# A change to a kernel

A Trainium2 kernel in raw Bass. Each change is traced through the code before it is run; then its result is given, and at the end why.

## The inputs

From the reference program:

~~~python
kernel_name = 'mk_adaln_d1_jaxref_r8_86e2e6'
~~~

The reference program's inputs, by name, type and shape:

~~~text
L0_attn_x: float32 [8, 256, 128]
L0_attn_time_decay: float32 [128]
L0_attn_time_first: float32 [128]
L0_attn_time_shift: float32 [1, 1, 128]
L0_attn_Wk: float32 [128, 128]
L0_attn_Wv: float32 [128, 128]
L0_attn_Wr: float32 [128, 128]
L0_attn_Wck: float32 [128, 512]
L0_attn_Wcv: float32 [512, 128]
L0_attn_Wcr: float32 [128, 128]
L0_attn_ln1_g: float32 [128]
L0_attn_ln1_b: float32 [128]
L0_attn_ln2_g: float32 [128]
L0_attn_ln2_b: float32 [128]
L0_ffn_w_gate: float32 [128, 8]
L0_ffn_w1: float32 [8, 128, 256]
L0_ffn_w3: float32 [8, 128, 256]
L0_ffn_w2: float32 [8, 256, 128]
L0_c: float32 [8, 128]
L0_wmod: float32 [128, 768]
~~~

## The kernel

This version passes the check below. Parts that the changes do not touch are left out, as marked.

~~~python
from contextlib import ExitStack
import concourse.bass as bass
from concourse import mybir
F32 = mybir.dt.float32
I32 = mybir.dt.int32
U32 = mybir.dt.uint32
ALU = mybir.AluOpType
ACT = mybir.ActivationFunctionType
AX_X = mybir.AxisListType.X
RMAX = bass.bass_isa.ReduceOp.max
P = 128
LN_EPS = 1e-5
MIN_GATE = 0.25
PP_START = -1e38
R_CAP = 2.0 ** 60
K_SAFE = 12.0
W_SAFE = 16.0
class Steps:
    def __init__(self, sem, names):
        self.sem, self.per = sem, len(names)
        self.at = {n: i + 1 for i, n in enumerate(names)}
        self.now = 0
    def value(self, group, name):
        return group * self.per + self.at[name]
    def step(self, name):
        assert self.at[name] == self.now % self.per + 1, name
        self.now += 1
        return 1
def first(g):
    return isinstance(g, int) and g == 0
def adaln_rwkv_moe(nc, x, time_decay, time_first, time_shift, Wk, Wv, Wr, Wck, Wcv, Wcr,
                   ln1_g, ln1_b, ln2_g, ln2_b, w_gate, w1, w3, w2, c, wmod, out):
    B, T, C = x.shape
    E, _, HID = w1.shape
    assert C == P and P % B == 0
    TS = P // B
    NT = T // TS
    GT = 2
    NG = NT // GT
    GS = GT * TS
    GN = GT * P
    N = B * T
    QT = 4
    NQ = NT // QT
# ... lines 45 to 52 stand in the diff
        def pb(name):
            return ctx.enter_context(nc.psum_tensor(name, [P, 512], F32))
        def sem(name):
            return ctx.enter_context(nc.semaphore(name))
        def steps(name, names):
            return Steps(sem(name), names)
        X = sb("X", [P, NT, C])
        H = sb("H", [P, NT, C])
        HSh = sb("HSh", [P, B + N])
        K = sb("K", [P, N])
        V = sb("V", [P, N])
        SR = sb("SR", [P, N])
        Q = sb("Q", [P, N])
        YS = sb("YS", [P, N])
        H3T = sb("H3T", [P, N])
# ... lines 68 to 81 left out
        MOD = sb("MOD", [P, 6, C])
        GSG = sb("GSG", [P, 2, C])
        GAB = sb("GAB", [P, 2, C])
        VEC = sb("VEC", [P, 8])
        w_v, u_v, g1_v, b1_v, g2_v, b2_v, sh_v = (VEC[:, i:i + 1] for i in range(7))
        UE = sb("UE", [P, 2])
# ... lines 88 to 97 left out
        KM = sb("KM", [P, 6])
        KMM = sb("KMM", [P, 1])
        KMA = sb("KMA", [P, 1])
        FLAG = sb("FLAG", [P, 1], I32)
        REC = sb("REC", [P, GS + 1, 6, B])
        RQ, RG, RR_, RBB, RU, RINV = range(6)
        F1 = sb("F1", [P, GS, B])
        F2 = sb("F2", [P, GS, B])
        F2V = sb("F2V", [P, GS, B])
        E1 = sb("E1", [P, GS, B])
        E2 = sb("E2", [P, GS, B])
        EB = sb("EB", [P, GS, B])
        EAA = sb("EAA", [P, GS, B])
        E2V = sb("E2V", [P, GS, B])
        DEN = sb("DEN", [P, GS, B])
        NUM = sb("NUM", [P, GS, B])
        RDEN = sb("RDEN", [P, GS, B])
        YY = sb("YY", [P, GN])
        AA = sb("AA", [P, GS + 1, B])
        ATT = sb("ATT", [P, GN])
        X1 = sb("X1", [P, GT, C])
# ... lines 119 to 139 left out
        WE = sb("WE", [P, GT, E])
        SL = sb("SL", [P, 2, HM * GN])
        HT = sb("HT", [P, 2, HM, GN])
# ... lines 143 to 156 left out
        pH3 = [pb("pH3a"), pb("pH3b")]
        pY = pb("pY")
        pA, pB, pC = pb("pA"), pb("pB"), pb("pC")
        x_first, x_rest = sem("x_first"), sem("x_rest")
        vec_in, c_in, wmod_in, wkvr_in = sem("vec_in"), sem("c_in"), sem("wmod_in"), sem("wkvr_in")
        mix_in, w1_in, w3_in, w2_in = sem("mix_in"), sem("w1_in"), sem("w3_in"), sem("w2_in")
        stored = sem("stored")
        pool_const = steps("pool_const", ["zero", "ident", "rest"])
        mod_act = steps("mod_act", ["silu", "ct"])
        mod_pe = steps("mod_pe", ["ct", "mod"])
        mod_dve = steps("mod_dve", ["copy0", "copy1", "ca", "cb", "sign", "abs", "size", "gate"])
        ln_dve = steps("ln_dve", [("st", n) for n in range(QT)] + [("ag", n) for n in range(QT)] + ["eps"]
                       + [("n", n) for n in range(QT)] + ["scaled", "h"]
                       + [("st2", n) for n in range(QT)] + [("ag2", n) for n in range(QT)] + ["eps2"]
                       + [("n2", n) for n in range(QT)])
        ln_pool = steps("ln_pool", ["rs", "rs2"])
# ... lines 173 to 185 stand in the diff
                                "t1", "xa", ("st3", 0), ("st3", 1), ("ag3", 0), ("ag3", 1), "eps3",
                                ("n3", 0), ("n3", 1),
                                "lg", ("mx", 0), ("mx", 1), ("ix", 0), ("ix", 1), "df", "ixf", "p1", "p2",
                                ("w", 0, 0), ("w", 0, 1), ("w", 1, 0), ("w", 1, 1), "wt"])
        a_pool = steps("a_pool", ["rs", "xg", "xr", "rs3", "hc", "h3"])
        a_act = steps("a_act", ["carry", "hs2", "rr", "re0", "sq0", "re1", "sq1", "h3s", "h3t", "th"])
        e_order = ["h0", "h1", "y0"] + [f"{n}{e + d}" for e in range(1, E - 1) for n, d in (("h", 1), ("y", 0))] \
            + [f"y{E - 1}"]
# ... lines 194 to 200 stand in the diff
        x_tok = x.rearrange("b (j s) c -> s b j c", s=TS)
        out_tok = out.rearrange("b (j s) c -> s b j c", s=TS)
        def row(v):
            return v.rearrange("(p o) -> p o", o=1)
        def cols(g, n=GN):
            return bass.ds(g * n, n)
# ... lines 207 to 212 left out
        def _(sp):
            for n in range(QT):
                sp.dma_start(X[:, n, :], x_tok[:, :, n, :]).then_inc(x_first, 16)
# ... lines 216 to 230 left out
        def _(pool):
            pool.memset(zero[:], 0.0).then_inc(pool_const.sem, pool_const.step("zero"))
            pool.wait_ge(pool_const.sem, pool_const.value(0, "zero"))
            pool.affine_select(out=ident[:], in_=zero[:], compare_op=ALU.not_equal, fill=1.0, base=0,
                                               pattern=[[-1, P]], channel_multiplier=1).then_inc(pool_const.sem, pool_const.step("ident"))
# ... lines 236 to 238 left out
            pool.memset(NHALF[:], -0.5).then_inc(pool_const.sem, pool_const.step("rest"))
            pool.wait_ge(pool_const.sem, pool_const.value(0, "rest"))
            def first_stage(q):
                for k, (eps, rs) in enumerate((("eps", "rs"), ("eps2", "rs2"))):
                    pool.wait_ge(ln_dve.sem, ln_dve.value(q, eps))
                    pool.tensor_tensor(RS[:, k, :], VE[:, k, :], NHALF[:], ALU.pow).then_inc(ln_pool.sem, ln_pool.step(rs))
            first_stage(0)
            with pool.Fori(1, NQ) as q:
                first_stage(q)
            pool.wait_ge(dk_dve.sem, dk_dve.value(0, "max"))
# ... lines 249 to 255 stand in the diff
                pool.tensor_tensor(DEN[:], EB[:], E2[:], ALU.add).then_inc(y_pool.sem, y_pool.step("den"))
            def a_ln2(g):
                pool.wait_ge(a_dve.sem, a_dve.value(g, "eps"))
                pool.tensor_tensor(RS[:, 0, 0:GT], VE[:, 0, 0:GT], NHALF[:, 0:GT], ALU.pow).then_inc(a_pool.sem, a_pool.step("rs"))
            def a_residual(g):
                pool.wait_ge(a_dve.sem, a_dve.value(g, "xa"))
                pool.tensor_tensor(XG[:], XA[:], gate_rows(0), ALU.mult).then_inc(a_pool.sem, a_pool.step("xg"))
                pool.wait_ge(a_pool.sem, a_pool.value(g, "xg"))
                pool.tensor_tensor(X[:, ranks(g), :], XG[:], X[:, ranks(g), :], ALU.add).then_inc(a_pool.sem, a_pool.step("xr"))
            def a_ln3(g):
                pool.wait_ge(a_dve.sem, a_dve.value(g, "eps3"))
# ... lines 267 to 274 left out
            def accumulate(g, e):
# ... lines 276 to 280 left out
                else:
                    pool.wait_ge(e_pool.sem, e_pool.value(g, f"a{e - 1}"))
                    pool.tensor_tensor(ACC[:], ACC[:], YW[:, e % 2], ALU.add).then_inc(e_pool.sem, e_pool.step(f"a{e}"))
            def finish(g):
                pool.wait_ge(e_pool.sem, e_pool.value(g, f"a{E - 1}"))
                pool.tensor_tensor(OG[:], ACC[:], gate_rows(1), ALU.mult).then_inc(e_pool.sem, e_pool.step("og"))
# ... lines 287 to 289 left out
                pool.tensor_tensor(OUT[:], OG[:], X[:, ranks(g), :], ALU.add).then_inc(e_pool.sem, e_pool.step("out"))
# ... lines 291 to 294 left out
            def turn(ya, e_g):
                if ya is not None:
                    y_part(ya)
                for e in range(E):
# ... lines 299 to 311 stand in the diff
                    finish(e_g)
            turn(0, None)
            turn(1, 0)
            with pool.Fori(1, NG - 1) as g:
# ... lines 316 to 318 left out
        def _(act):
# ... lines 320 to 329 left out
            act.wait_ge(mod_pe.sem, mod_pe.value(0, "ct"))
            act.copy(CT[:], pB[:, 0:P]).then_inc(mod_act.sem, mod_act.step("ct"))
            act.wait_ge(vec_in, 16 * 7)
            act.wait_ge(pool_const.sem, pool_const.value(0, "zero"))
            act.activation(HSh[:, 0:B], zero[:, 0:B], ACT.Identity, bias=sh_v).then_inc(shift_set, 1)
            def first_stage(q):
                act.wait_ge(ln_pe.sem, ln_pe.value(q, "t"))
                act.activation(HSh[:, bass.ds(q * QN + B, QN)], pA[:], ACT.Identity, bias=b1_v,
                                           scale=g1_v).then_inc(ln_act.sem, ln_act.step("hs"))
                act.wait_ge(ln_pe.sem, ln_pe.value(q, "k"))
                act.activation(H3T[:, cols(q, QN)], pH1[0][:], ACT.Abs).then_inc(ln_act.sem, ln_act.step("abs_k"))
                act.copy(K[:, cols(q, QN)], pH1[0][:]).then_inc(ln_act.sem, ln_act.step("k"))
                act.wait_ge(ln_pe.sem, ln_pe.value(q, "v"))
                act.copy(V[:, cols(q, QN)], pH3[0][:]).then_inc(ln_act.sem, ln_act.step("v"))
# ... lines 344 to 355 stand in the diff
                with act.Fori(0, T) as t:
                    act.wait_ge(slow_dve, t * 17 + 7)
                    act.activation(sE[:], sD[:], ACT.Exp).then_inc(slow_act, 1)
                    act.wait_ge(slow_dve, t * 17 + 16)
                    act.activation(sL[:], sBB[:], ACT.Ln).then_inc(slow_act, 1)
            def a_hs2(g):
                if not first(g):
                    act.wait_ge(a_pe.sem, a_pe.value(g - 1, "kk1"))
                    act.copy(HS2[:, 0:B], HS2[:, GN:GN + B]).then_inc(a_act.sem, a_act.step("carry"))
                    act.wait_ge(a_act.sem, a_act.value(g, "carry"))
                else:
                    act.activation(HS2[:, 0:B], zero[:, 0:B], ACT.Identity, bias=sh_v) \
                        .then_inc(a_act.sem, a_act.step("carry"))
                act.wait_ge(a_pe.sem, a_pe.value(g, "t_x2"))
                act.activation(HS2[:, B:B + GN], pA[:, 0:GN], ACT.Identity, bias=b2_v, scale=g2_v).then_inc(a_act.sem, a_act.step("hs2"))
            def a_mix(g):
                act.wait_ge(a_pe.sem, a_pe.value(g, "rr"))
                act.activation(RRT[:], pA[:, 0:GN], ACT.Tanh, scale=0.5).then_inc(a_act.sem, a_act.step("rr"))
# ... lines 374 to 380 left out
            def a_h3(g):
                act.wait_ge(a_pe.sem, a_pe.value(g, "t_h3"))
                act.copy(H3S[:], pB[:, 0:GN]).then_inc(a_act.sem, a_act.step("h3s"))
                act.copy(H3T[:, cols(g)], pB[:, 0:GN]).then_inc(a_act.sem, a_act.step("h3t"))
            def a_gate(g):
                act.wait_ge(a_dve.sem, a_dve.value(g, "df"))
# ... lines 387 to 395 stand in the diff
                if e >= 2:
                    act.wait_ge(e_pool.sem, e_pool.value(g, f"a{max(e - 2, 1)}"))
                elif not first(g):
                    act.wait_ge(e_pool.sem, e_pool.value(g - 1, f"a{E - 2 + e}"))
                act.wait_ge(e_pe.sem, e_pe.value(g, f"y{e}"))
                if e == 0:
                    act.wait_ge(e_dve.sem, e_dve.value(g, "we"))
                for t in range(GT):
                    act.activation(YW[:, e % 2, t], pY[:, t * C:(t + 1) * C], ACT.Copy,
                                              scale=WE[:, t, e:e + 1]).then_inc(e_act.sem, e_act.step(f"w{e}.{t}"))
            def turn(ya, e_g):
                if e_g is not None:
                    silu(e_g, 0)
                for e in range(E):
                    if e_g is not None:
                        if e + 1 < E:
# ... lines 412 to 424 stand in the diff
            with act.Fori(1, NG - 1) as g:
                turn(g + 1, g)
            turn(None, NG - 1)
        @block.vector
        def _(dve):
            def wait_apart(semaphore, value):
# ... lines 431 to 451 stand in the diff
                def one(t, n):
# ... lines 453 to 505 stand in the diff
            dve.memset(REC[:, 0, RBB, :], 1.0).then_inc(wkv_start.sem, wkv_start.step("bb"))
# ... lines 507 to 607 stand in the diff
                    dve.wait_ge(a_pool.sem, a_pool.value(g - 1, "hc"))
# ... lines 609 to 682 stand in the diff
                dve.memset(sPP[:], PP_START)
                dve.memset(sAA[:], 0.0)
                dve.memset(sBB[:], 1.0).then_inc(slow_copy, 1)
                dve.wait_ge(slow_copy, 1)
                dve.sem_clear(slow_copy)
                with dve.Fori(0, T) as t:
# ... lines 689 to 712 left out
                    link(dve.tensor_tensor(sT[:, 6], sT[:, 4], sE[:, 1], ALU.add))
                    link(dve.reciprocal(sT[:, 7], sT[:, 6]))
                    link(dve.tensor_tensor(YS[:, cols(t, B)], sT[:, 0], sT[:, 7], ALU.mult))
                    link(dve.tensor_tensor(sBB[:], sT[:, 5], sE[:, 3], ALU.add))
# ... lines 717 to 724 stand in the diff
                general_path()
            turn(1, 0, None)
            turn(2, 1, 0)
            with dve.Fori(1, NG - 2) as g:
# ... lines 729 to 732 left out
        def _(pe):
            pe.wait_ge(pool_const.sem, pool_const.value(0, "ident"))
            pe.wait_ge(mod_act.sem, mod_act.value(0, "silu"))
            pe.transpose(pB[:, 0:P], CS[:], ident[:]).then_inc(mod_pe.sem, mod_pe.step("ct"))
# ... lines 737 to 739 left out
            pe.matmul(pY[:, 0:256], CT[:], WMOD[:, 512:768], start=True, stop=True).then_inc(mod_pe.sem, mod_pe.step("mod"))
            pe.wait_ge(wkvr_in, 48)
            pe.wait_ge(shift_set, 1)
            def first_stage(q):
                if not first(q):
                    pe.wait_ge(ln_act.sem, ln_act.value(q - 1, "r"))
                for n in range(QT):
                    pe.wait_ge(ln_dve.sem, ln_dve.value(q, ("n2", n)))
                    ins = pe.transpose(pA[:, n * P:(n + 1) * P], HN[:, n, :], ident[:])
                ins.then_inc(ln_pe.sem, ln_pe.step("t"))
                pe.wait_ge(ln_act.sem, ln_act.value(q, "hs"))
                for w, p, name in ((WK, pH1[0], "k"), (WV, pH3[0], "v"), (WR, pH1[1], "r")):
                    pe.matmul(p[:], w[:], HSh[:, cols(q, QN)], start=True, stop=True).then_inc(ln_pe.sem, ln_pe.step(name))
# ... lines 753 to 758 left out
            pe.wait_ge(mod_dve.sem, mod_dve.value(0, "copy1"))
# ... lines 760 to 767 left out
                pe.wait_ge(y_dve.sem, y_dve.value(g, "att"))
                to_tokens(g, lambda n: ATT[:, n * P:(n + 1) * P], pA, "t_att")
            def a_x2(g):
                pe.wait_ge(a_dve.sem, a_dve.value(g, ("n", GT - 1)))
                to_tokens(g, lambda n: X2N[:, n, :], pA, "t_x2")
# ... lines 773 to 797 left out
            def a_logits(g):
                pe.wait_ge(a_act.sem, a_act.value(g, "h3s"))
                for n in range(GT):
                    ins = pe.matmul(pC[:, n * E:(n + 1) * E], H3S[:, n * P:(n + 1) * P], WG[:], start=True, stop=True)
                ins.then_inc(a_pe.sem, a_pe.step("logits"))
            def hidden(g, e):
# ... lines 804 to 819 stand in the diff
                    pe.wait_ge(e_act.sem, e_act.value(g - 1, f"w{E - 1}.{GT - 1}"))
                for n in range(GT):
                    for m in range(HM):
# ... lines 823 to 825 left out
            def turn(ya, e_g):
                if e_g is not None:
                    hidden(e_g, 0)
                for e in range(E):
                    if e_g is not None:
                        if e + 1 < E:
# ... lines 832 to 848 stand in the diff
            with pe.Fori(1, NG - 1) as g:
                turn(g + 1, g)
# ... lines 851 to 873 left out
~~~

## The check

Each version is built for the chip and then run in the instruction-level simulator with its race detector on. The run must end, and the outputs must be finite and agree with the reference within bounds. A version can fail by a data race, a semaphore race, a deadlock, NaN or inf, wrong values, a read of memory that it has not written, or a refusal by the build. The simulator fills memory that was never written with NaN and refuses most reads of bytes that still belong to an earlier tile.

## Change 1, to the kernel above

~~~diff
--- before.py
+++ after.py
@@ -45,8 +45,7 @@
     QN = QT * P
     FM = Wck.shape[1] // P
     HM = HID // P
-    STEPS_OF_SLOT = [0, 5, 5, 5, 5, 4, 4, 4]
-    assert sum(STEPS_OF_SLOT) == GS and len(STEPS_OF_SLOT) == E
+    RP = 4
     with ExitStack() as ctx:
         def sb(name, shape, dt=F32):
             return ctx.enter_context(nc.sbuf_tensor(name, shape, dt))
@@ -173,13 +172,13 @@
         ln_pe = steps("ln_pe", ["t", "k", "v", "r"])
         ln_act = steps("ln_act", ["hs", "abs_k", "k", "v", "r"])
         shift_set = sem("shift_set")
-        dk_dve = steps("dk_dve", ["dk", "clip", "km", "wu", "um", "max", "flag"])
-        q_act = steps("q_act", ["u", "iu", "q"])
+        dk_dve = steps("dk_dve", ["dk0", "clip0", "dk", "clip", "km", "wu", "um", "max", "flag"])
+        q_act = steps("q_act", ["u", "iu", "q0", "q"])
         kmax_all = sem("kmax_all")
         wkv = steps("wkv", ["q", "carry"] + [(n, s) for s in range(GS) for n in ("rb", "u", "inv", "g")])
         wkv_start = steps("wkv_start", ["z", "g", "bb", "inv", "aa"])
-        y_dve = steps("y_dve", ["f1", "f2", "f2v"] + [("aa", b) for b in range(B)]
-                      + ["e1", "e2", "eb", "ea", "carry", "num", "rden", "y", "att"])
+        y_dve = steps("y_dve", ["f1", "f2", "e1", "e2", "eb", "f2v"] + [("aa", b) for b in range(B)]
+                      + ["ea", "carry", "num"] + [("rden", i) for i in range(RP)] + ["y", "att"])
         y_pool = steps("y_pool", ["e2v", "den"])
         a_pe = steps("a_pe", ["t_att", "t_x2", "rr", "kk0", "kk1", "kv", "t_h3", "logits"])
         a_dve = steps("a_dve", ["x1", ("st", 0), ("st", 1), ("ag", 0), ("ag", 1), "eps", ("n", 0), ("n", 1),
@@ -194,7 +193,7 @@
         e_pe = steps("e_pe", e_order)
         act_order = [n for o in e_order for n in ([f"s{o[1:]}"] if o[0] == "h" else [f"w{o[1:]}.{t}" for t in range(GT)])]
         e_act = steps("e_act", act_order)
-        e_dve = steps("e_dve", ["we"] + [f"m{e}" for e in range(E)])
+        e_dve = steps("e_dve", ["we"] + [f"m{e}.{m}" for e in range(E) for m in range(HM)])
         e_pool = steps("e_pool", [f"a{e}" for e in range(1, E)] + ["og", "out"])
         passed = sem("passed")
         slow_dve, slow_act, slow_copy = sem("slow_dve"), sem("slow_act"), sem("slow_copy")
@@ -249,7 +248,7 @@
             pool.partition_all_reduce(KMA[:], KMM[:], P, RMAX).then_inc(kmax_all, 1)
             def y_part(g):
                 if not first(g):
-                    pool.wait_ge(y_dve.sem, y_dve.value(g - 1, "rden"))
+                    pool.wait_ge(y_dve.sem, y_dve.value(g - 1, ("rden", RP - 1)))
                 pool.wait_ge(y_dve.sem, y_dve.value(g, "e2"))
                 pool.tensor_tensor(E2V[:], E2[:], tile3(V[:, cols(g)]), ALU.mult).then_inc(y_pool.sem, y_pool.step("e2v"))
                 pool.wait_ge(y_dve.sem, y_dve.value(g, "eb"))
@@ -299,13 +298,12 @@
                     if e_g is not None and e >= 2:
                         accumulate(e_g, e - 1)
                     if ya is not None:
-                        if e == 1:
+                        if e == 2:
                             a_ln2(ya)
-                        if e == 4:
+                        if e == 6:
                             a_residual(ya)
-                        if e == 5:
                             a_ln3(ya)
-                        if e == 6:
+                        if e == 7:
                             a_h3(ya)
                 if e_g is not None:
                     accumulate(e_g, E - 1)
@@ -344,12 +342,14 @@
                 act.wait_ge(ln_pe.sem, ln_pe.value(q, "r"))
                 act.activation(SR[:, cols(q, QN)], pH1[1][:], ACT.Tanh, scale=0.5).then_inc(ln_act.sem, ln_act.step("r"))
             first_stage(0)
+            act.activation(UE[:, 0:1], u_v, ACT.Exp).then_inc(q_act.sem, q_act.step("u"))
+            act.activation(UE[:, 1:2], u_v, ACT.Exp, scale=-1.0).then_inc(q_act.sem, q_act.step("iu"))
+            act.wait_ge(dk_dve.sem, dk_dve.value(0, "clip0"))
+            act.activation(Q[:, 0:GN], YS[:, 0:GN], ACT.Exp, bias=w_v).then_inc(q_act.sem, q_act.step("q0"))
             with act.Fori(1, NQ) as q:
                 first_stage(q)
-            act.activation(UE[:, 0:1], u_v, ACT.Exp).then_inc(q_act.sem, q_act.step("u"))
-            act.activation(UE[:, 1:2], u_v, ACT.Exp, scale=-1.0).then_inc(q_act.sem, q_act.step("iu"))
             act.wait_ge(dk_dve.sem, dk_dve.value(0, "clip"))
-            act.activation(Q[:, 0:N - B], YS[:, 0:N - B], ACT.Exp, bias=w_v).then_inc(q_act.sem, q_act.step("q"))
+            act.activation(Q[:, GN:N - B], YS[:, GN:N - B], ACT.Exp, bias=w_v).then_inc(q_act.sem, q_act.step("q"))
             act.wait_ge(dk_dve.sem, dk_dve.value(0, "flag"))
             outside = act.value_load(FLAG[0:1, 0:1])
             with act.If(outside > 0):
@@ -387,9 +387,9 @@
                 act.activation(TH[:], DF[:], ACT.Tanh, scale=0.5).then_inc(a_act.sem, a_act.step("th"))
             def silu(g, e):
                 if e >= 2:
-                    act.wait_ge(e_dve.sem, e_dve.value(g, f"m{e - 2}"))
+                    act.wait_ge(e_dve.sem, e_dve.value(g, f"m{e - 2}.{HM - 1}"))
                 elif not first(g):
-                    act.wait_ge(e_dve.sem, e_dve.value(g - 1, f"m{E - 2 + e}"))
+                    act.wait_ge(e_dve.sem, e_dve.value(g - 1, f"m{E - 2 + e}.{HM - 1}"))
                 act.wait_ge(e_pe.sem, e_pe.value(g, f"h{e}"))
                 act.activation(SL[:, e % 2], pH1[e % 2][:], ACT.Silu).then_inc(e_act.sem, e_act.step(f"s{e}"))
             def weigh(g, e):
@@ -412,13 +412,12 @@
                             silu(e_g, e + 1)
                         weigh(e_g, e)
                     if ya is not None:
-                        if e == 2:
+                        if e == 3:
                             a_hs2(ya)
-                        if e == 3:
+                        if e == 4:
                             a_mix(ya)
-                        if e == 6:
+                        if e == 7:
                             a_h3(ya)
-                        if e == 7:
                             a_gate(ya)
             turn(0, None)
             turn(1, 0)
@@ -431,21 +430,21 @@
                 dve.wait_ge(semaphore, value)
                 if not isinstance(value, int):
                     dve.sem_inc(passed, 1)
-            dve.wait_ge(mod_pe.sem, mod_pe.value(0, "mod"))
-            mod2 = MOD[:].rearrange("p k c -> p (k c)")
-            dve.tensor_copy(mod2[:, 0:512], pH3[1][:]).then_inc(mod_dve.sem, mod_dve.step("copy0"))
-            dve.tensor_copy(mod2[:, 512:768], pY[:, 0:256]).then_inc(mod_dve.sem, mod_dve.step("copy1"))
-            dve.wait_ge(mod_dve.sem, mod_dve.value(0, "copy1"))
-            dve.tensor_scalar(MOD[:, 1, :], MOD[:, 1, :], 1.0, None, ALU.add).then_inc(mod_dve.sem, mod_dve.step("ca"))
-            dve.tensor_scalar(MOD[:, 4, :], MOD[:, 4, :], 1.0, None, ALU.add).then_inc(mod_dve.sem, mod_dve.step("cb"))
-            gates = MOD[:].rearrange("p (i k) c -> p i k c", i=2)[:, :, 2, :]
-            dve.tensor_scalar(GSG[:], gates, 0.0, 2.0, ALU.is_ge, ALU.mult).then_inc(mod_dve.sem, mod_dve.step("sign"))
-            dve.scalar_tensor_tensor(GAB[:], gates, -1.0, gates, ALU.mult, ALU.max).then_inc(mod_dve.sem, mod_dve.step("abs"))
-            dve.wait_ge(mod_dve.sem, mod_dve.value(0, "abs"))
-            dve.tensor_scalar(GAB[:], GAB[:], MIN_GATE, None, ALU.max).then_inc(mod_dve.sem, mod_dve.step("size"))
-            dve.wait_ge(mod_dve.sem, mod_dve.value(0, "size"))
-            dve.scalar_tensor_tensor(GAB[:], GSG[:], -1.0, GAB[:], ALU.add, ALU.mult).then_inc(mod_dve.sem, mod_dve.step("gate"))
-            dve.wait_ge(pool_const.sem, pool_const.value(0, "rest"))
+            def modulation():
+                dve.wait_ge(mod_pe.sem, mod_pe.value(0, "mod"))
+                mod2 = MOD[:].rearrange("p k c -> p (k c)")
+                dve.tensor_copy(mod2[:, 0:512], pH3[1][:]).then_inc(mod_dve.sem, mod_dve.step("copy0"))
+                dve.tensor_copy(mod2[:, 512:768], pY[:, 0:256]).then_inc(mod_dve.sem, mod_dve.step("copy1"))
+                dve.wait_ge(mod_dve.sem, mod_dve.value(0, "copy1"))
+                dve.tensor_scalar(MOD[:, 1, :], MOD[:, 1, :], 1.0, None, ALU.add).then_inc(mod_dve.sem, mod_dve.step("ca"))
+                dve.tensor_scalar(MOD[:, 4, :], MOD[:, 4, :], 1.0, None, ALU.add).then_inc(mod_dve.sem, mod_dve.step("cb"))
+                gates = MOD[:].rearrange("p (i k) c -> p i k c", i=2)[:, :, 2, :]
+                dve.tensor_scalar(GSG[:], gates, 0.0, 2.0, ALU.is_ge, ALU.mult).then_inc(mod_dve.sem, mod_dve.step("sign"))
+                dve.scalar_tensor_tensor(GAB[:], gates, -1.0, gates, ALU.mult, ALU.max).then_inc(mod_dve.sem, mod_dve.step("abs"))
+                dve.wait_ge(mod_dve.sem, mod_dve.value(0, "abs"))
+                dve.tensor_scalar(GAB[:], GAB[:], MIN_GATE, None, ALU.max).then_inc(mod_dve.sem, mod_dve.step("size"))
+                dve.wait_ge(mod_dve.sem, mod_dve.value(0, "size"))
+                dve.scalar_tensor_tensor(GAB[:], GSG[:], -1.0, GAB[:], ALU.add, ALU.mult).then_inc(mod_dve.sem, mod_dve.step("gate"))
             def first_stage(q):
                 def tiles(n=None):
                     return bass.ds(q * QT, QT) if n is None else bass.ds(q * QT + n, 1)
@@ -453,53 +452,81 @@
                     return t[:, tiles(n), :].rearrange("p o c -> p (o c)")
                 for n in range(QT):
                     dve.bn_stats(STAT[:, 0, n, :], one(X, n)).then_inc(ln_dve.sem, ln_dve.step(("st", n)))
+                    yield
                 for n in range(QT):
                     wait_apart(ln_dve.sem, ln_dve.value(q, ("st", n)))
                     dve.bn_aggr(MV[:, 0, n, :], STAT[:, 0, n, :]).then_inc(ln_dve.sem, ln_dve.step(("ag", n)))
+                    yield
                 dve.wait_ge(ln_dve.sem, ln_dve.value(q, ("ag", QT - 1)))
                 dve.tensor_scalar(VE[:, 0, :], MV[:, 0, :, 1], LN_EPS, None, ALU.add).then_inc(ln_dve.sem, ln_dve.step("eps"))
+                yield
                 dve.wait_ge(ln_pool.sem, ln_pool.value(q, "rs"))
                 for n in range(QT):
                     dve.tensor_scalar(XN[:, n, :], one(X, n), MV[:, 0, n, 0:1], RS[:, 0, n:n + 1],
                                                   ALU.subtract, ALU.mult).then_inc(ln_dve.sem, ln_dve.step(("n", n)))
+                    yield
+                if first(q):
+                    modulation()
                 dve.wait_ge(ln_dve.sem, ln_dve.value(q, ("n", QT - 1)))
                 dve.tensor_tensor(XN[:], XN[:], MOD[:, 1:2, :].broadcast_to((P, QT, C)), ALU.mult).then_inc(ln_dve.sem, ln_dve.step("scaled"))
+                yield
                 dve.wait_ge(ln_dve.sem, ln_dve.value(q, "scaled"))
                 dve.tensor_tensor(H[:, tiles(), :], XN[:], MOD[:, 0:1, :].broadcast_to((P, QT, C)),
                                               ALU.add).then_inc(ln_dve.sem, ln_dve.step("h"))
+                yield
                 wait_apart(ln_dve.sem, ln_dve.value(q, "h"))
                 for n in range(QT):
                     dve.bn_stats(STAT[:, 1, n, :], one(H, n)).then_inc(ln_dve.sem, ln_dve.step(("st2", n)))
+                    yield
                 for n in range(QT):
                     wait_apart(ln_dve.sem, ln_dve.value(q, ("st2", n)))
                     dve.bn_aggr(MV[:, 1, n, :], STAT[:, 1, n, :]).then_inc(ln_dve.sem, ln_dve.step(("ag2", n)))
+                    yield
                 dve.wait_ge(ln_dve.sem, ln_dve.value(q, ("ag2", QT - 1)))
                 dve.tensor_scalar(VE[:, 1, :], MV[:, 1, :, 1], LN_EPS, None, ALU.add).then_inc(ln_dve.sem, ln_dve.step("eps2"))
+                yield
                 dve.wait_ge(ln_pool.sem, ln_pool.value(q, "rs2"))
                 if not first(q):
                     dve.wait_ge(ln_pe.sem, ln_pe.value(q - 1, "t"))
                 for n in range(QT):
                     dve.tensor_scalar(HN[:, n, :], one(H, n), MV[:, 1, n, 0:1], RS[:, 1, n:n + 1],
                                                   ALU.subtract, ALU.mult).then_inc(ln_dve.sem, ln_dve.step(("n2", n)))
-            dve.wait_ge(x_first, 16 * QT)
-            first_stage(0)
-            dve.wait_ge(x_rest, 16 * (NT - QT))
-            with dve.Fori(1, NQ) as q:
-                first_stage(q)
-            dve.wait_ge(ln_act.sem, ln_act.value(NQ - 1, "k"))
-            dve.wait_ge(vec_in, 16 * 7)
-            dve.tensor_tensor(YS[:, 0:N - B], K[:, 0:N - B], K[:, B:N], ALU.subtract).then_inc(dk_dve.sem, dk_dve.step("dk"))
-            dve.wait_ge(dk_dve.sem, dk_dve.value(0, "dk"))
-            dve.tensor_scalar(YS[:, 0:N - B], YS[:, 0:N - B], -2.0 * K_SAFE, 2.0 * K_SAFE,
-                                          ALU.max, ALU.min).then_inc(dk_dve.sem, dk_dve.step("clip"))
-            dve.tensor_reduce(KM[:, 0:1], H3T[:], AX_X, ALU.max).then_inc(dk_dve.sem, dk_dve.step("km"))
-            dve.scalar_tensor_tensor(KM[:, 4:6], VEC[:, 0:2], -1.0, VEC[:, 0:2], ALU.mult, ALU.max).then_inc(dk_dve.sem, dk_dve.step("wu"))
-            dve.wait_ge(dk_dve.sem, dk_dve.value(0, "wu"))
-            dve.tensor_scalar(KM[:, 1:3], KM[:, 4:6], K_SAFE / W_SAFE, None, ALU.mult).then_inc(dk_dve.sem, dk_dve.step("um"))
-            dve.wait_ge(dk_dve.sem, dk_dve.value(0, "um"))
-            dve.tensor_reduce(KMM[:], KM[:, 0:3], AX_X, ALU.max).then_inc(dk_dve.sem, dk_dve.step("max"))
-            dve.wait_ge(kmax_all, 1)
-            dve.tensor_scalar(FLAG[:], KMA[:], -1.0, None, ALU.is_gt).then_inc(dk_dve.sem, dk_dve.step("flag"))
+                    yield
+            def first_difference():
+                dve.wait_ge(ln_act.sem, ln_act.value(0, "k"))
+                dve.wait_ge(vec_in, 16 * 7)
+                dve.tensor_tensor(YS[:, 0:GN], K[:, 0:GN], K[:, B:GN + B], ALU.subtract) \
+                    .then_inc(dk_dve.sem, dk_dve.step("dk0"))
+                dve.wait_ge(dk_dve.sem, dk_dve.value(0, "dk0"))
+                dve.tensor_scalar(YS[:, 0:GN], YS[:, 0:GN], -2.0 * K_SAFE, 2.0 * K_SAFE, ALU.max, ALU.min) \
+                    .then_inc(dk_dve.sem, dk_dve.step("clip0"))
+            def other_differences():
+                dve.wait_ge(ln_act.sem, ln_act.value(NQ - 1, "k"))
+                dve.tensor_tensor(YS[:, GN:N - B], K[:, GN:N - B], K[:, GN + B:N], ALU.subtract) \
+                    .then_inc(dk_dve.sem, dk_dve.step("dk"))
+                dve.wait_ge(dk_dve.sem, dk_dve.value(0, "dk"))
+                dve.tensor_scalar(YS[:, GN:N - B], YS[:, GN:N - B], -2.0 * K_SAFE, 2.0 * K_SAFE,
+                                  ALU.max, ALU.min).then_inc(dk_dve.sem, dk_dve.step("clip"))
+                yield
+                dve.tensor_reduce(KM[:, 0:1], H3T[:], AX_X, ALU.max).then_inc(dk_dve.sem, dk_dve.step("km"))
+                dve.scalar_tensor_tensor(KM[:, 4:6], VEC[:, 0:2], -1.0, VEC[:, 0:2], ALU.mult, ALU.max) \
+                    .then_inc(dk_dve.sem, dk_dve.step("wu"))
+                yield
+                dve.wait_ge(dk_dve.sem, dk_dve.value(0, "wu"))
+                dve.tensor_scalar(KM[:, 1:3], KM[:, 4:6], K_SAFE / W_SAFE, None, ALU.mult) \
+                    .then_inc(dk_dve.sem, dk_dve.step("um"))
+                yield
+                dve.wait_ge(dk_dve.sem, dk_dve.value(0, "um"))
+                dve.tensor_reduce(KMM[:], KM[:, 0:3], AX_X, ALU.max).then_inc(dk_dve.sem, dk_dve.step("max"))
+                for _ in range(6):
+                    yield
+                dve.wait_ge(kmax_all, 1)
+                dve.tensor_scalar(FLAG[:], KMA[:], K_SAFE, None, ALU.is_gt).then_inc(dk_dve.sem, dk_dve.step("flag"))
+            def rest_of_first_stage():
+                dve.wait_ge(x_rest, 16 * (NT - QT))
+                for q in range(1, NQ):
+                    yield from first_stage(q)
+                yield from other_differences()
             dve.memset(REC[:, 0, :, :], 0.0).then_inc(wkv_start.sem, wkv_start.step("z"))
             dve.wait_ge(wkv_start.sem, wkv_start.value(0, "z"))
             dve.memset(REC[:, 0, RG, :], 1.0).then_inc(wkv_start.sem, wkv_start.step("g"))
@@ -507,101 +534,129 @@
             dve.memset(REC[:, 0, RINV, :], 1e30).then_inc(wkv_start.sem, wkv_start.step("inv"))
             dve.memset(AA[:, 0, :], 0.0).then_inc(wkv_start.sem, wkv_start.step("aa"))
             dve.wait_ge(wkv_start.sem, wkv_start.value(0, "aa"))
-            dve.wait_ge(q_act.sem, q_act.value(0, "q"))
             def wkv_begin(g):
                 if not first(g):
-                    dve.wait_ge(wkv.sem, wkv.value(g - 1, ("g", GS - 1)))
+                    dve.wait_ge(y_dve.sem, y_dve.value(g - 1, "eb"))
                 dve.tensor_copy(REC[:, 0:GS, RQ, :], tile3(Q[:, cols(g)])).then_inc(wkv.sem, wkv.step("q"))
                 if first(g):
                     dve.tensor_copy(KM[:, 3:4], KM[:, 0:1]).then_inc(wkv.sem, wkv.step("carry"))
                 else:
                     dve.tensor_copy(REC[:, 0, RG:, :], REC[:, GS, RG:, :]).then_inc(wkv.sem, wkv.step("carry"))
                 dve.wait_ge(wkv.sem, wkv.value(g, "carry"))
-            def wkv_steps(g, s0, s1):
-                for s in range(s0, s1):
+            def wkv_steps(g, side):
+                for s in range(GS):
                     if s > 0:
                         dve.wait_ge(wkv.sem, wkv.value(g, ("g", s - 1)))
                     u2 = REC[:, s, RU:RU + 1, :].broadcast_to((P, 2, B))
                     dve.scalar_tensor_tensor(REC[:, s + 1, RR_:RBB + 1, :], u2, 1.0,
                                                       REC[:, s, RQ:RG + 1, :], ALU.add, ALU.mult).then_inc(wkv.sem, wkv.step(("rb", s)))
+                    next(side, None)
                     dve.wait_ge(wkv.sem, wkv.value(g, ("rb", s)))
                     dve.scalar_tensor_tensor(REC[:, s + 1, RU, :], REC[:, s + 1, RR_, :], R_CAP,
                                                       REC[:, s + 1, RBB, :], ALU.min, ALU.mult).then_inc(wkv.sem, wkv.step(("u", s)))
                     dve.reciprocal(REC[:, s + 1, RINV, :], REC[:, s + 1, RR_, :]).then_inc(wkv.sem, wkv.step(("inv", s)))
+                    next(side, None)
                     dve.wait_ge(wkv.sem, wkv.value(g, ("inv", s)))
                     dve.tensor_scalar(REC[:, s + 1, RG, :], REC[:, s + 1, RINV, :], 1.0 / R_CAP, 1.0,
                                                ALU.max, ALU.min).then_inc(wkv.sem, wkv.step(("g", s)))
-            def y_scan(g):
-                dve.wait_ge(wkv.sem, wkv.value(g, ("g", GS - 1)))
-                dve.tensor_scalar(F1[:], REC[:, 0:GS, RR_, :], 1.0, None, ALU.min).then_inc(y_dve.sem, y_dve.step("f1"))
-                dve.tensor_scalar(F2[:], REC[:, 0:GS, RINV, :], 1.0, None, ALU.min).then_inc(y_dve.sem, y_dve.step("f2"))
-                dve.wait_ge(y_dve.sem, y_dve.value(g, "f2"))
+                    next(side, None)
+                for _ in side:
+                    pass
+            def y_records(g):
                 if first(g):
                     dve.wait_ge(ln_act.sem, ln_act.value(NQ - 1, "r"))
-                    dve.wait_ge(q_act.sem, q_act.value(0, "iu"))
+                else:
+                    dve.wait_ge(y_dve.sem, y_dve.value(g - 1, "att"))
+                    dve.wait_ge(y_pool.sem, y_pool.value(g - 1, "den"))
+                dve.wait_ge(wkv.sem, wkv.value(g, ("g", GS - 1)))
+                dve.tensor_scalar(F1[:], REC[:, 0:GS, RR_, :], 1.0, None, ALU.min) \
+                    .then_inc(y_dve.sem, y_dve.step("f1"))
+                dve.tensor_scalar(F2[:], REC[:, 0:GS, RINV, :], 1.0, None, ALU.min) \
+                    .then_inc(y_dve.sem, y_dve.step("f2"))
+                dve.tensor_scalar(E1[:], REC[:, 0:GS, RR_, :], UE[:, 1:2], 1.0, ALU.mult, ALU.min) \
+                    .then_inc(y_dve.sem, y_dve.step("e1"))
+                dve.tensor_scalar(E2[:], REC[:, 0:GS, RINV, :], UE[:, 0:1], 1.0, ALU.mult, ALU.min) \
+                    .then_inc(y_dve.sem, y_dve.step("e2"))
+                dve.wait_ge(y_dve.sem, y_dve.value(g, "e1"))
+                dve.tensor_tensor(EB[:], E1[:], REC[:, 0:GS, RBB, :], ALU.mult).then_inc(y_dve.sem, y_dve.step("eb"))
+            def y_scan(g):
+                dve.wait_ge(y_dve.sem, y_dve.value(g, "f2"))
                 dve.tensor_tensor(F2V[:], F2[:], tile3(V[:, cols(g)]), ALU.mult).then_inc(y_dve.sem, y_dve.step("f2v"))
+                yield
                 dve.wait_ge(y_dve.sem, y_dve.value(g, "f2v"))
                 for b in range(B):
                     dve.tensor_tensor_scan(AA[:, 1:, b], F1[:, :, b], F2V[:, :, b], AA[:, 0, b:b + 1],
-                                                      ALU.mult, ALU.add).then_inc(y_dve.sem, y_dve.step(("aa", b)))
-                if not first(g):
-                    dve.wait_ge(y_pool.sem, y_pool.value(g - 1, "den"))
-                dve.tensor_scalar(E1[:], REC[:, 0:GS, RR_, :], UE[:, 1:2], 1.0, ALU.mult, ALU.min).then_inc(y_dve.sem, y_dve.step("e1"))
-                dve.tensor_scalar(E2[:], REC[:, 0:GS, RINV, :], UE[:, 0:1], 1.0, ALU.mult, ALU.min).then_inc(y_dve.sem, y_dve.step("e2"))
-                dve.wait_ge(y_dve.sem, y_dve.value(g, "e1"))
-                dve.tensor_tensor(EB[:], E1[:], REC[:, 0:GS, RBB, :], ALU.mult).then_inc(y_dve.sem, y_dve.step("eb"))
+                                           ALU.mult, ALU.add).then_inc(y_dve.sem, y_dve.step(("aa", b)))
+                    if b % 2:
+                        yield
+                dve.wait_ge(y_dve.sem, y_dve.value(g, ("aa", B - 1)))
                 dve.tensor_tensor(EAA[:], E1[:], AA[:, 0:GS, :], ALU.mult).then_inc(y_dve.sem, y_dve.step("ea"))
+                yield
+            def y_att(g):
                 dve.wait_ge(y_dve.sem, y_dve.value(g, "ea"))
                 dve.tensor_copy(AA[:, 0, :], AA[:, GS, :]).then_inc(y_dve.sem, y_dve.step("carry"))
-            def y_att(g):
                 dve.wait_ge(y_pool.sem, y_pool.value(g, "e2v"))
-                dve.wait_ge(y_dve.sem, y_dve.value(g, "carry"))
                 dve.tensor_tensor(NUM[:], EAA[:], E2V[:], ALU.add).then_inc(y_dve.sem, y_dve.step("num"))
+                yield
                 dve.wait_ge(y_pool.sem, y_pool.value(g, "den"))
-                dve.reciprocal(RDEN[:], DEN[:]).then_inc(y_dve.sem, y_dve.step("rden"))
-                dve.wait_ge(y_dve.sem, y_dve.value(g, "rden"))
+                piece = GS // RP
+                for i in range(RP):
+                    dve.reciprocal(RDEN[:, i * piece:(i + 1) * piece, :], DEN[:, i * piece:(i + 1) * piece, :]) \
+                        .then_inc(y_dve.sem, y_dve.step(("rden", i)))
+                    yield
+                dve.wait_ge(y_dve.sem, y_dve.value(g, ("rden", RP - 1)))
                 dve.tensor_tensor(tile3(YY[:]), NUM[:], RDEN[:], ALU.mult).then_inc(y_dve.sem, y_dve.step("y"))
+                yield
                 wait_apart(y_dve.sem, y_dve.value(g, "y"))
                 with dve.If(outside > 0):
                     dve.tensor_copy(YY[:], YS[:, cols(g)]).then_inc(slow_copy, 1)
                     wait_apart(slow_copy, g + 1)
                 if not first(g):
                     dve.wait_ge(a_pe.sem, a_pe.value(g - 1, "t_att"))
-                dve.scalar_tensor_tensor(ATT[:], SR[:, cols(g)], 1.0, YY[:], ALU.add, ALU.mult).then_inc(y_dve.sem, y_dve.step("att"))
+                dve.scalar_tensor_tensor(ATT[:], SR[:, cols(g)], 1.0, YY[:], ALU.add, ALU.mult) \
+                    .then_inc(y_dve.sem, y_dve.step("att"))
+                yield
             def norm(g, src, k, stat, aggr, eps):
                 for n in range(GT):
                     dve.bn_stats(STAT[:, k, n, :], src(n)).then_inc(a_dve.sem, a_dve.step((stat, n)))
+                    yield
                 for n in range(GT):
                     wait_apart(a_dve.sem, a_dve.value(g, (stat, n)))
                     dve.bn_aggr(MV[:, k, n, :], STAT[:, k, n, :]).then_inc(a_dve.sem, a_dve.step((aggr, n)))
+                    yield
                 dve.wait_ge(a_dve.sem, a_dve.value(g, (aggr, GT - 1)))
                 dve.tensor_scalar(VE[:, k, 0:GT], MV[:, k, 0:GT, 1], LN_EPS, None, ALU.add).then_inc(a_dve.sem, a_dve.step(eps))
+                yield
             def xr(g):
                 return lambda n: X[:, bass.ds(g * GT + n, 1), :].rearrange("p o c -> p (o c)")
             def a_x1(g):
                 dve.wait_ge(a_pe.sem, a_pe.value(g, "t_att"))
                 pa = pA[:, 0:GN].rearrange("p (n c) -> p n c", c=C)
                 dve.scalar_tensor_tensor(X1[:], pa, 0.5, H[:, ranks(g), :], ALU.mult, ALU.add).then_inc(a_dve.sem, a_dve.step("x1"))
+                yield
                 wait_apart(a_dve.sem, a_dve.value(g, "x1"))
-                norm(g, lambda n: X1[:, n, :], 0, "st", "ag", "eps")
+                yield from norm(g, lambda n: X1[:, n, :], 0, "st", "ag", "eps")
             def a_x2(g):
                 dve.wait_ge(a_pool.sem, a_pool.value(g, "rs"))
                 for n in range(GT):
                     dve.tensor_scalar(X2N[:, n, :], X1[:, n, :], MV[:, 0, n, 0:1], RS[:, 0, n:n + 1],
                                                  ALU.subtract, ALU.mult).then_inc(a_dve.sem, a_dve.step(("n", n)))
+                    yield
             def a_mixed(g):
                 dve.wait_ge(a_pe.sem, a_pe.value(g, "kv"))
                 dve.wait_ge(a_act.sem, a_act.value(g, "rr"))
                 kv = pA[:, 0:GN].rearrange("p (n c) -> p n c", c=C)
                 dve.scalar_tensor_tensor(T1[:], RRT[:].rearrange("p (n c) -> p n c", c=C), 1.0, kv,
                                                     ALU.add, ALU.mult).then_inc(a_dve.sem, a_dve.step("t1"))
+                yield
                 dve.wait_ge(a_dve.sem, a_dve.value(g, "t1"))
                 if not first(g):
                     dve.wait_ge(a_pool.sem, a_pool.value(g - 1, "xg"))
                 dve.scalar_tensor_tensor(XA[:], T1[:], 0.5, X1[:], ALU.mult, ALU.add).then_inc(a_dve.sem, a_dve.step("xa"))
+                yield
             def a_stats3(g):
                 wait_apart(a_pool.sem, a_pool.value(g, "xr"))
-                norm(g, xr(g), 1, "st3", "ag3", "eps3")
+                yield from norm(g, xr(g), 1, "st3", "ag3", "eps3")
             def a_n3(g):
                 dve.wait_ge(a_pool.sem, a_pool.value(g, "rs3"))
                 if not first(g):
@@ -609,74 +664,95 @@
                 for n in range(GT):
                     dve.tensor_scalar(N3[:, n, :], xr(g)(n), MV[:, 1, n, 0:1], RS[:, 1, n:n + 1],
                                                  ALU.subtract, ALU.mult).then_inc(a_dve.sem, a_dve.step(("n3", n)))
+                    yield
             def a_top2(g):
                 dve.wait_ge(a_pe.sem, a_pe.value(g, "logits"))
                 dve.tensor_copy(LG[:], pC[:, 0:GT * E].rearrange("p (n e) -> p n e", e=E)).then_inc(a_dve.sem, a_dve.step("lg"))
+                yield
                 wait_apart(a_dve.sem, a_dve.value(g, "lg"))
                 for n in range(GT):
                     dve.max(MX[:, n, :], LG[:, n, :]).then_inc(a_dve.sem, a_dve.step(("mx", n)))
+                    yield
                 wait_apart(a_dve.sem, a_dve.value(g, ("mx", GT - 1)))
                 for n in range(GT):
                     dve.max_index(IX[:, n, :], MX[:, n, :], LG[:, n, :]).then_inc(a_dve.sem, a_dve.step(("ix", n)))
+                    yield
                 dve.tensor_tensor(DF[:], MX[:, :, 0], MX[:, :, 1], ALU.subtract).then_inc(a_dve.sem, a_dve.step("df"))
+                yield
                 dve.wait_ge(a_dve.sem, a_dve.value(g, ("ix", GT - 1)))
                 dve.tensor_copy(IXF[:], IX[:, :, 0:2]).then_inc(a_dve.sem, a_dve.step("ixf"))
+                yield
             def a_weights(g):
                 dve.wait_ge(a_act.sem, a_act.value(g, "th"))
                 dve.tensor_scalar(PR[:, :, 0], TH[:], 0.5, 0.5, ALU.mult, ALU.add).then_inc(a_dve.sem, a_dve.step("p1"))
+                yield
                 dve.tensor_scalar(PR[:, :, 1], TH[:], -0.5, 0.5, ALU.mult, ALU.add).then_inc(a_dve.sem, a_dve.step("p2"))
+                yield
                 dve.wait_ge(a_dve.sem, a_dve.value(g, "p2"))
                 for n in range(GT):
                     for k in range(2):
                         dve.tensor_scalar(WA[:, k, n, :], IOTA[:], IXF[:, n, k:k + 1], PR[:, n, k:k + 1],
                                                      ALU.is_equal, ALU.mult).then_inc(a_dve.sem, a_dve.step(("w", n, k)))
+                        yield
                 dve.wait_ge(a_dve.sem, a_dve.value(g, ("w", 1, 1)))
                 dve.tensor_tensor(WT[:], WA[:, 0], WA[:, 1], ALU.add).then_inc(a_dve.sem, a_dve.step("wt"))
+                yield
             def weights_in(g):
                 if not first(g):
                     dve.wait_ge(e_act.sem, e_act.value(g - 1, f"w{E - 1}.{GT - 1}"))
                 dve.wait_ge(a_dve.sem, a_dve.value(g, "wt"))
                 dve.tensor_copy(WE[:], WT[:]).then_inc(e_dve.sem, e_dve.step("we"))
+                yield
             def hidden(g, e):
                 if e >= 2:
                     dve.wait_ge(e_pe.sem, e_pe.value(g, f"y{e - 2}"))
                 elif not first(g):
                     dve.wait_ge(e_pe.sem, e_pe.value(g - 1, f"y{E - 2 + e}"))
                 dve.wait_ge(e_act.sem, e_act.value(g, f"s{e}"))
-                dve.tensor_tensor(HT[:, e % 2].rearrange("p m n -> p (m n)"), SL[:, e % 2],
-                                             pH3[e % 2][:], ALU.mult).then_inc(e_dve.sem, e_dve.step(f"m{e}"))
+                for m in range(HM):
+                    part = slice(m * GN, (m + 1) * GN)
+                    dve.tensor_tensor(HT[:, e % 2, m, :], SL[:, e % 2, part], pH3[e % 2][:, part], ALU.mult) \
+                        .then_inc(e_dve.sem, e_dve.step(f"m{e}.{m}"))
+                    yield
+            def side_work(ya, e_g):
+                def expert(e):
+                    if e_g is not None:
+                        yield from hidden(e_g, e)
+                if e_g is not None:
+                    yield from weights_in(e_g)
+                yield from expert(0)
+                if ya is not None:
+                    yield from y_scan(ya)
+                yield from expert(1)
+                if ya is not None:
+                    yield from y_att(ya)
+                yield from expert(2)
+                if ya is not None:
+                    yield from a_x1(ya)
+                yield from expert(3)
+                if ya is not None:
+                    yield from a_x2(ya)
+                yield from expert(4)
+                yield from expert(5)
+                if ya is not None:
+                    yield from a_mixed(ya)
+                yield from expert(6)
+                if ya is not None:
+                    yield from a_stats3(ya)
+                    yield from a_n3(ya)
+                yield from expert(7)
+                if ya is not None:
+                    yield from a_top2(ya)
+                    yield from a_weights(ya)
             def turn(w_g, ya, e_g):
-                if e_g is not None:
-                    weights_in(e_g)
-                    hidden(e_g, 0)
                 if ya is not None:
-                    y_scan(ya)
-                if e_g is not None:
-                    hidden(e_g, 1)
-                if ya is not None:
-                    y_att(ya)
+                    y_records(ya)
+                side = side_work(ya, e_g)
                 if w_g is not None:
                     wkv_begin(w_g)
-                done = 0
-                for e in range(E):
-                    if e_g is not None and e >= 2:
-                        hidden(e_g, e)
-                    if w_g is not None:
-                        wkv_steps(w_g, done, done + STEPS_OF_SLOT[e])
-                        done += STEPS_OF_SLOT[e]
-                    if ya is not None:
-                        if e == 0:
-                            a_x1(ya)
-                        if e == 1:
-                            a_x2(ya)
-                        if e == 4:
-                            a_mixed(ya)
-                        if e == 5:
-                            a_stats3(ya)
-                            a_n3(ya)
-                        if e == 7:
-                            a_top2(ya)
-                            a_weights(ya)
+                    wkv_steps(w_g, side)
+                for _ in side:
+                    pass
             def general_path():
                 count = [0]
                 per = 17
@@ -717,8 +793,15 @@
                     dve.wait_ge(slow_act, t * 2 + 2)
                     link(dve.tensor_tensor(sPP[:], sT[:, 8], sL[:], ALU.add))
                     assert count[0] == per
+            dve.wait_ge(pool_const.sem, pool_const.value(0, "rest"))
+            dve.wait_ge(x_first, 16 * QT)
+            for _ in first_stage(0):
+                pass
+            first_difference()
+            dve.wait_ge(q_act.sem, q_act.value(0, "q0"))
             wkv_begin(0)
-            wkv_steps(0, 0, GS)
+            wkv_steps(0, rest_of_first_stage())
+            dve.wait_ge(q_act.sem, q_act.value(0, "q"))
             dve.wait_ge(dk_dve.sem, dk_dve.value(0, "flag"))
             outside = dve.value_load(FLAG[0:1, 0:1])
             with dve.If(outside > 0):
@@ -804,16 +887,16 @@
                 if e == 0:
                     pe.wait_ge(a_act.sem, a_act.value(g, "h3t"))
                 if e >= 2:
-                    pe.wait_ge(e_dve.sem, e_dve.value(g, f"m{e - 2}"))
+                    pe.wait_ge(e_dve.sem, e_dve.value(g, f"m{e - 2}.{HM - 1}"))
                 elif not first(g):
-                    pe.wait_ge(e_dve.sem, e_dve.value(g - 1, f"m{E - 2 + e}"))
+                    pe.wait_ge(e_dve.sem, e_dve.value(g - 1, f"m{E - 2 + e}.{HM - 1}"))
                 for w, p in ((W1, pH1[e % 2]), (W3, pH3[e % 2])):
                     for m in range(HM):
                         ins = pe.matmul(p[:, m * GN:(m + 1) * GN], w[:, e, m * P:(m + 1) * P], H3T[:, cols(g)],
                                         start=True, stop=True)
                 ins.then_inc(e_pe.sem, e_pe.step(f"h{e}"))
             def project(g, e):
-                pe.wait_ge(e_dve.sem, e_dve.value(g, f"m{e}"))
+                pe.wait_ge(e_dve.sem, e_dve.value(g, f"m{e}.{HM - 1}"))
                 if e >= 1:
                     pe.wait_ge(e_act.sem, e_act.value(g, f"w{e - 1}.{GT - 1}"))
                 elif not first(g):
@@ -832,17 +915,16 @@
                             hidden(e_g, e + 1)
                         project(e_g, e)
                     if ya is not None:
-                        if e == 1:
+                        if e == 2:
                             a_att(ya)
-                        if e == 2:
+                        if e == 3:
                             a_x2(ya)
-                        if e == 3:
+                        if e == 4:
                             a_mix(ya)
-                        if e == 4:
+                        if e == 5:
                             a_kv(ya)
-                        if e == 6:
+                        if e == 7:
                             a_h3(ya)
-                        if e == 7:
                             a_logits(ya)
             turn(0, None)
             turn(1, 0)
~~~

### Trace

1. Hunks in order.
- `RP = 4` replaces `STEPS_OF_SLOT`.
- `dk_dve` gains `dk0`, `clip0`; `q_act` gains `q0`; `y_dve` is reordered and `rden` becomes four steps; `e_dve` gets one step per (e, m).
- Pool: the wait on `rden` names the last piece, and the slots of `a_ln2`, `a_residual`, `a_ln3`, `a_h3` move.
- ACT: `UE` and `Q[:, 0:GN]` move before its `Fori(1, NQ)`; `Q[:, GN:N - B]` follows it; slots move.
- DVE: `modulation()` moves inside `first_stage(0)`, and stage bodies become generators.
- DVE: the differences in `YS` split in two; the `FLAG` threshold goes from -1.0 to `K_SAFE`.
- DVE: `wkv_steps` interleaves a side generator; `y_records` is split from `y_scan`; `hidden` multiplies per m.
- DVE start: `wkv_begin(0)` now comes before the rest of the first stage.
- PE: waits use `m{e}.{HM - 1}`; slots move.

2. Do the step names still come in their declared order? DVE emits `dk0, clip0` in `first_difference`, then `dk, clip, km, wu, um, max, flag`. ACT emits `u, iu, q0, q`. `y_records` gives `f1, f2, e1, e2, eb`; `y_scan` gives `f2v`, the `aa` steps and `ea`; `y_att` gives `carry, num, rden 0..3, y, att`. These match the lists. The unrolled `for q in range(1, NQ)` on DVE against symbolic `Fori` loops elsewhere gives the same cumulative counts.

3. Can the first part of Q be built early? `STEPS_OF_SLOT` summed to 32, so GS = 32; GN = 256, TS = 16, B = 8, QN = 512. `K[:, B:GN + B]` is columns 8..263, inside quarter 0 (0..511), covered by `ln_act.value(0, "k")`. `clip0` waits `dk0`; ACT waits `clip0`; DVE waits `q0` before copying `Q[:, cols(0)]`. The later `dk` writes `YS` from column 256, disjoint from ACT's read of 0..255. No race is found there.

4. Does `modulation()` arrive before its readers? It is called in the q = 0 pass after the `n` steps and before `scaled`. `scaled` reads `MOD[:, 1]`, changed by `ca`; the wait on `size` covers `ca` by cumulative count. PE's `mod` depends only on Pool and ACT start-up, so no cycle forms. `pH3[1]` and `pY` are read here while PE's first stage writes `pA`, `pH1` and `pH3[0]`, which are other banks.

5. Start of the recurrence. Emission order on DVE is now `first_stage(0)`, `first_difference()`, wait `q0`, `wkv_begin(0)`, then `wkv_steps(0, rest_of_first_stage())`. In `wkv_begin(0)`:
`dve.tensor_copy(KM[:, 3:4], KM[:, 0:1]).then_inc(wkv.sem, wkv.step("carry"))`.
Who writes `KM[:, 0:1]` before it? The only printed writer is `dve.tensor_reduce(KM[:, 0:1], H3T[:], AX_X, ALU.max)`, step `km`. Before the change it ran ahead of `wkv_begin(0)`.

6. Now `km` is in `other_differences`, reached by `yield from` at the end of `rest_of_first_stage`, whose first `next` comes after `rb` of step s = 0. So `carry` is issued, and waited for with `wkv.value(0, "carry")`, before any side instruction. The q = 1 stage must pass before `km`, so the order is fixed on every schedule. The other writes to `KM` (`4:6` at `wu`, `1:3` at `um`) touch other columns and are also later. `first_difference` writes only `YS`. The left-out Pool and ACT start-up lines show no `KM` write in print, and the old code needed none, since every column it read was produced first.

7. Does that value matter? `KM[:, 3:4]` is read by nothing printed; `KMM` reduces `KM[:, 0:3]`, after `km` has written column 0. The copy is a placeholder for the `carry` count, so the output would not become NaN from it. The read itself still takes 128 never-written words, which the simulator holds as NaN, and the check refuses such a read.

8. REC reuse: `wkv_begin(g)` now waits `eb(g - 1)`. The readers of `REC` in `y_records` are `f1, f2, e1, e2, eb`, all at or before `eb` in the count. The copy from `REC[:, GS]` needs `("g", 31)`, which `y_records` waited for. Closed by those waits.

9. Buffers reused in `y_records(g)`: the `att(g - 1)` wait covers the `F1`, `F2` and `E1` readers on DVE; `den(g - 1)` covers Pool's reads of `E2` and `EB`. Pool rewrites `DEN` and `E2V` only after `("rden", 3)` of g - 1, which follows `num`. Four pieces of 8 cover all 32 rows of `DEN`. The AA carry waits `ea`, and the next scan comes after `att`. These accesses are ordered.

10. Deadlock in a middle turn? DVE runs m2 before `a_x1`; PE at e = 2 does `hidden(3)` (needs m1) and `project(2)` (needs m2), then `a_att`. PE at e = 3 needs m3, which DVE issues before waiting for Pool's `rs`; Pool gives it at e = 2. At e = 5, PE's `a_kv` follows m5 and DVE's `a_mixed` sits between m5 and m6. Pool's `a_residual` and `a_ln3` at e = 6 need `xa` and `eps3`, neither behind m7. PE's e = 7 tail needs m7, issued before `a_top2`. The chains advance.

11. Split multiply: `project` waits for `m{e}.{HM - 1}`, and `silu` and PE's `hidden` wait for the same step of the expert two before, the last half each time, so both halves of `HT` are complete and `SL` and `pH3` are free. `H3T` is read by `km` before ACT's `h3t` overwrites it, since ACT waits `flag` first.

12. The threshold: -1.0 forced the general path, as `KMA` is at least an absolute value; with `K_SAFE` the flag decides. The recurrence result then may reach the output. Nothing printed contradicts it, though its numeric accuracy cannot be read off.

13. Ranking: the read of `KM[:, 0:1]` in `wkv_begin(0)` comes early and is certain on every schedule. The remaining doubt is whether the report names it as a never-written read or as NaN on the way. The forecast is a stop at that copy for reading unwritten SBUF.

Verdict before the run: it reads memory that it has not written, or goes out of bounds (chance of passing: 8 in 100).

### Result

The version read memory that it had not written, or went out of bounds.

~~~text
RuntimeError: Attempt to read data for sbuf tensor KM (id: 44) accessed memory that's uninitialized
~~~

## Trying a fix

Steps 5 and 6 of the trace found this fault: the "uninitialized" read of `KM` (id: 44) is `dve.tensor_copy(KM[:, 3:4], KM[:, 0:1])` in `wkv_begin(0)`, ahead of `km`. A repair that keeps the copy needs a written one-column source; `AA[:, 0, 0:1]` is zeroed and waited for.

~~~diff
--- before.py
+++ after.py
@@ -540,5 +540,5 @@
                 dve.tensor_copy(REC[:, 0:GS, RQ, :], tile3(Q[:, cols(g)])).then_inc(wkv.sem, wkv.step("q"))
                 if first(g):
-                    dve.tensor_copy(KM[:, 3:4], KM[:, 0:1]).then_inc(wkv.sem, wkv.step("carry"))
+                    dve.tensor_copy(KM[:, 3:4], AA[:, 0, 0:1]).then_inc(wkv.sem, wkv.step("carry"))
                 else:
                     dve.tensor_copy(REC[:, 0, RG:, :], REC[:, GS, RG:, :]).then_inc(wkv.sem, wkv.step("carry"))
~~~

The copy now reads a column that the `AA` memset wrote and that the wait for `aa` covers before `wkv_begin(0)`. `KM[:, 3:4]` stays outside the reduced columns 0 to 2, and the `carry` count and the early start of the recurrence are kept. No space is added. The remaining risk is a fault that the early stop hid: a race or a deadlock in the moved slots, or the accuracy of the recurrence now that `K_SAFE` decides. The waits traced make a pass likely. Chance of passing: 84 in 100.

The patched version passed the check.

The run confirms that the copy's source was the fault and that no other one stopped the check; the patched version was not run on a chip. The patch cures the fault: the copy now reads a column that the `AA` memset has filled, and nothing printed uses the copied value. No wait is added and no overlap or part of the change is given up. Another place to mend is the step itself, with a write that reads nothing in place of the copy.

## Why change 1 failed

The deciding rule, that a read of never-written memory is refused, comes from the check's own description. In the first kernel the work now in `other_differences` ran inline before `wkv_begin(0)`, and the waits on `um` and `kmax_all` covered `km`.

On a chip the copy would likely only move stale bits: no printed line reads `KM[:, 3:4]`. Not run on a chip.

The trace in hindsight. The reached cause is the real one, and steps 5 and 6 decided it. The numbers recount: the slots sum to 32, TS is 16, B is 8, GN is 256, and `K[:, B:GN + B]` ends at column 263. Step 4's "depends only on Pool and ACT start-up" does not name the load: the matmul also reads `WMOD`, which an input load must fill, and the lines of that load and its wait are left out. Its conclusion that no cycle forms agrees with the patched version's pass. Step 6 also relies on left-out lines holding no `KM` write; the message settles that. Step 13's doubt, unwritten read or NaN, is settled as an unwritten read. Steps 8 to 12 are consistent with the patched version passing with those lines unchanged. No second fault was named, and none showed.

To carry over. When a change moves a producer into work interleaved behind a loop, look up every remaining reader of its buffer, including a dummy copy that only keeps a semaphore count, and check that none can run before the producer's write, whether it stands ahead of the interleaving or inside it.
